# A change to a kernel

A Trainium2 kernel in Tile for eight cores. Each change is traced through the code before it is run; then its result is given, and at the end why.

## The inputs

From the reference program:

~~~python
kernel_name = 'mk_adj_ffn_d1_adj_r2_a5049e'
~~~

The reference program's inputs, by name, type and shape, before any split over the cores:

~~~text
x: bfloat16 [10000, 128]
adj: bfloat16 [10000, 10000]
L0_gnn_item_feat: bfloat16 [10000, 128]
L0_gnn_W_item: bfloat16 [128, 128]
L0_gnn_b_item: bfloat16 [128]
L0_gnn_W_user: bfloat16 [128, 128]
L0_gnn_b_user: bfloat16 [128]
L0_ffn_gate_w: bfloat16 [128, 8]
L0_ffn_gate_b: bfloat16 [8]
L0_ffn_W1: bfloat16 [8, 128, 256]
L0_ffn_b1: bfloat16 [8, 256]
L0_ffn_W2: bfloat16 [8, 256, 128]
L0_ffn_b2: bfloat16 [8, 128]
~~~

## The kernel

This version passes the check below.

~~~python
from concourse import mybir
BF = mybir.dt.bfloat16
F32 = mybir.dt.float32
U32 = mybir.dt.uint32
ALU = mybir.AluOpType
ACT = mybir.ActivationFunctionType
NBLK = 10
ROWS = 1250
QC = 2500
NB = 40
FS = 320
FO = 32
def input_shard_spec():
    ax = ("core_a", "core_b", "hbm")
    return {"x": (ax, None), "adj": (ax, None)}
def kernel(tc, ins, outs):
    nc = tc.nc
    adj, x, feat = ins["adj"], ins["x"], ins["L0_gnn_item_feat"]
    out = outs[0]
    with (
        tc.sbuf_pool(name="const", bufs=1) as cp,
        tc.sbuf_pool(name="tr", bufs=2) as tp,
        tc.sbuf_pool(name="work", bufs=2) as wp,
        tc.psum_pool(name="pagg", bufs=2) as pagg,
        tc.psum_pool(name="pmisc", bufs=2) as pm,
        tc.psum_pool(name="ph", bufs=2) as ph,
        tc.psum_pool(name="py", bufs=1) as py,
    ):
        nat = [cp.tile([128, 4, 2 * 32 * NB], BF, name=f"nat{i}") for i in range(3)]
        for n in nat:
            nc.gpsimd.memset(n[:, :, QC:], 0.0)
        F = cp.tile([128, NB, FS], BF, name="F")
        nc.gpsimd.memset(F[:, NB - 1, :], 0.0)
        nc.gpsimd.memset(F[:, :, FO - 1:FO], 1.0)
        nc.gpsimd.memset(F[:, :, FO + 256:FO + 257], 1.0)
        ones = cp.tile([128, 128], F32, name="ones")
        nc.gpsimd.memset(ones[:], 1.0)
        ident = cp.tile([128, 128], F32, name="ident")
        nc.gpsimd.affine_select(out=ident[:], in_=ones[:], pattern=[[-1, 128]], base=0,
                                channel_multiplier=1, compare_op=ALU.is_equal, fill=0.0)
        identb = cp.tile([128, 128], BF, name="identb")
        nc.vector.tensor_copy(out=identb[:], in_=ident[:])
        onesb = cp.tile([1, 128], BF, name="onesb")
        nc.vector.memset(onesb[:], 1.0)
        mhalf = cp.tile([128, 1], F32, name="mhalf")
        nc.gpsimd.memset(mhalf[:], -0.5)
        euler = cp.tile([128, 8], F32, name="euler")
        nc.gpsimd.memset(euler[:], 2.718281828459045)
        iota = cp.tile([128, 8], F32, name="iota")
        for e in range(8):
            nc.gpsimd.memset(iota[:, e:e + 1], float(e))
        def load_adj(blk):
            n = nat[blk % 3]
            for rr in range(4):
                r0 = blk * 128 + rr * 32
                nr = min(32, ROWS - r0)
                for g in range(4):
                    nc.sync.dma_start(out=n[g * 32:g * 32 + nr, rr, :QC], in_=adj[r0:r0 + nr, g * QC:(g + 1) * QC])
        def load_feat(g):
            src = feat[g * QC:(g + 1) * QC, :]
            nc.sync.dma_start(
                out=F[g * 32:g * 32 + 32, :NB - 1, FO:FO + 256],
                in_=src[:39 * 64, :].rearrange("(b i q) c -> i b (q c)", i=32, q=2))
            nc.sync.dma_start(
                out=F[g * 32:g * 32 + 2, NB - 1, FO:FO + 256],
                in_=src[39 * 64:, :].rearrange("(i q) c -> i (q c)", q=2))
        xs = cp.tile([128, NBLK, 128], BF, name="xs")
        nc.gpsimd.memset(xs[:, 9, :], 0.0)
        nc.scalar.dma_start(out=xs[:, :9, :], in_=x[:1152, :].rearrange("(b p) c -> p b c", p=128))
        nc.scalar.dma_start(out=xs[:96, 9, :], in_=x[1152:1248, :])
        nc.scalar.dma_start(out=xs[96:98, 9, :], in_=x[1248:1250, :])
        wi_n = cp.tile([128, 128], BF, name="wi_n")
        nc.scalar.dma_start(out=wi_n[:], in_=ins["L0_gnn_W_item"][:, :])
        wu_n = cp.tile([128, 128], BF, name="wu_n")
        nc.scalar.dma_start(out=wu_n[:], in_=ins["L0_gnn_W_user"][:, :])
        bu = cp.tile([1, 128], BF, name="bu")
        nc.scalar.dma_start(out=bu[:], in_=ins["L0_gnn_b_user"][None, :])
        bi = cp.tile([1, 128], BF, name="bi")
        nc.scalar.dma_start(out=bi[:], in_=ins["L0_gnn_b_item"][None, :])
        gb = cp.tile([1, 8], BF, name="gb")
        nc.scalar.dma_start(out=gb[:], in_=ins["L0_ffn_gate_b"][None, :])
        gw_b = cp.tile([128, 8], BF, name="gw_b")
        nc.scalar.dma_start(out=gw_b[:], in_=ins["L0_ffn_gate_w"][:, :])
        b1n = cp.tile([16, 128], BF, name="b1n")
        nc.scalar.dma_start(out=b1n[:], in_=ins["L0_ffn_b1"][:, :].rearrange("e (k h) -> (e k) h", k=2))
        b2 = cp.tile([8, 128], BF, name="b2")
        nc.scalar.dma_start(out=b2[:], in_=ins["L0_ffn_b2"][:, :])
        load_adj(0)
        for g in range(4):
            load_feat(g)
        load_adj(1)
        w1 = cp.tile([128, 8, 256], BF, name="w1")
        nc.sync.dma_start(out=w1[:], in_=ins["L0_ffn_W1"][:, :, :].rearrange("e d h -> d e h"))
        w2 = cp.tile([128, 16, 128], BF, name="w2")
        nc.sync.dma_start(out=w2[:], in_=ins["L0_ffn_W2"][:, :, :].rearrange("e (k h) d -> h (e k) d", k=2))
        pt = pm.tile([128, 512], F32, name="m")
        ptb = pt[:].bitcast(BF)
        nc.tensor.transpose(ptb[:, 0:128], wi_n[:], identb[:])
        wiT = cp.tile([128, 128], F32, name="wiT")
        nc.vector.tensor_copy(out=wiT[:], in_=ptb[:, 0:128])
        pt = pm.tile([128, 512], F32, name="m")
        ptb = pt[:].bitcast(BF)
        nc.tensor.transpose(ptb[:, 0:128], wu_n[:], identb[:])
        wuT = cp.tile([128, 128], BF, name="wuT")
        nc.vector.tensor_copy(out=wuT[:], in_=ptb[:, 0:128])
        pt = pm.tile([128, 512], F32, name="m")
        ptb = pt[:].bitcast(BF)
        nc.tensor.transpose(ptb[:, 0:16], b1n[:], identb[:16, :16])
        b1 = cp.tile([128, 16], F32, name="b1")
        nc.vector.tensor_copy(out=b1[:], in_=ptb[:, 0:16])
        pt = pm.tile([128, 512], F32, name="m")
        nc.tensor.matmul(pt[:, 0:128], lhsT=onesb[:], rhs=bi[:], start=True, stop=True)
        bib = cp.tile([128, 128], F32, name="bib")
        nc.vector.tensor_copy(out=bib[:], in_=pt[:, 0:128])
        pt = pm.tile([128, 512], F32, name="m")
        nc.tensor.matmul(pt[:, 0:8], lhsT=onesb[:], rhs=gb[:], start=True, stop=True)
        gbb = cp.tile([128, 8], F32, name="gbb")
        nc.vector.tensor_copy(out=gbb[:], in_=pt[:, 0:8])
        gw = cp.tile([128, 8], F32, name="gw")
        nc.vector.tensor_copy(out=gw[:], in_=gw_b[:])
        xnT = cp.tile([128, NBLK, 128], BF, name="xnT")
        for blk in range(NBLK):
            st = wp.tile([128, 6], F32, name="st1")
            nc.vector.bn_stats(out=st[:], in_=xs[:, blk, :])
            mv = wp.tile([128, 2], F32, name="mv1")
            nc.vector.bn_aggr(out=mv[:], in_=st[:])
            rs = wp.tile([128, 1], F32, name="rs1")
            nc.gpsimd.tensor_scalar(out=rs[:], in0=mv[:, 1:2], scalar1=1e-5, scalar2=None, op0=ALU.add)
            nc.gpsimd.tensor_tensor(out=rs[:], in0=rs[:], in1=mhalf[:], op=ALU.pow)
            xn = wp.tile([128, 128], BF, name="xn1")
            nc.vector.tensor_scalar(out=xn[:], in0=xs[:, blk, :], scalar1=mv[:, 0:1], scalar2=rs[:], op0=ALU.subtract, op1=ALU.mult)
            pt = pm.tile([128, 512], F32, name="m")
            ptb = pt[:].bitcast(BF)
            nc.tensor.transpose(ptb[:, 0:128], xn[:], identb[:])
            nc.scalar.copy(out=xnT[:, blk, :], in_=ptb[:, 0:128])
        outb = cp.tile([128, NBLK, 128], BF, name="outb")
        every = cp.tile([128, 8, NBLK, 128], BF, name="every")
        def stream(blk):
            n = nat[blk % 3]
            T = tp.tile([128, NB, 4, 32], U32, name="T")
            for rr in range(4):
                nc.vector.transpose(out=T[:, :, rr, :], in_=n[:, rr, :].bitcast(U32).rearrange("p (b i) -> p b i", i=32))
            Tb = T[:].rearrange("p b r j -> p b (r j)").bitcast(BF).rearrange("p b (u q) -> p b u q", q=2)
            P = pagg.tile([128, 512], F32, name="P")
            for b in range(NB):
                for q in range(2):
                    nc.tensor.matmul(
                        P[:, q:q + 129], lhsT=Tb[:, b, :, q], rhs=F[:, b, FO - 1 + q * 129:FO - 1 + q * 129 + 129],
                        start=(b == 0 and q == 0), stop=(b == NB - 1 and q == 1), skip_group_check=True)
            return P
        def post(blk, P):
            sa = wp.tile([128, 130], F32, name="sa")
            nc.scalar.copy(out=sa[:], in_=P[:, 0:130])
            s = wp.tile([128, 1], F32, name="s")
            nc.vector.tensor_add(out=s[:], in0=sa[:, 0:1], in1=sa[:, 129:130])
            p1 = pm.tile([128, 512], F32, name="m")
            nc.tensor.transpose(p1[:, 0:128], sa[:, 1:129], ident[:])
            aT = wp.tile([128, 128], F32, name="aT")
            nc.scalar.copy(out=aT[:], in_=p1[:, 0:128])
            p2 = pm.tile([128, 512], F32, name="m")
            nc.tensor.matmul(p2[:, 0:128], lhsT=xnT[:, blk, :], rhs=wuT[:], start=True, stop=False)
            nc.tensor.matmul(p2[:, 0:128], lhsT=onesb[:], rhs=bu[:], start=False, stop=False)
            nc.tensor.matmul(p2[:, 0:128], lhsT=aT[:], rhs=wiT[:], start=False, stop=True)
            t = wp.tile([128, 128], F32, name="t")
            nc.vector.scalar_tensor_tensor(out=t[:], in0=bib[:], scalar=s[:], in1=p2[:, 0:128], op0=ALU.mult, op1=ALU.add)
            x1 = wp.tile([128, 128], F32, name="x1")
            nc.vector.scalar_tensor_tensor(out=x1[:], in0=t[:], scalar=0.0, in1=xs[:, blk, :], op0=ALU.max, op1=ALU.add)
            st = wp.tile([128, 6], F32, name="st")
            nc.vector.bn_stats(out=st[:], in_=x1[:])
            mv = wp.tile([128, 2], F32, name="mv")
            nc.vector.bn_aggr(out=mv[:], in_=st[:])
            rs = wp.tile([128, 1], F32, name="rs")
            nc.gpsimd.tensor_scalar(out=rs[:], in0=mv[:, 1:2], scalar1=1e-5, scalar2=None, op0=ALU.add)
            nc.gpsimd.tensor_tensor(out=rs[:], in0=rs[:], in1=mhalf[:], op=ALU.pow)
            xn = wp.tile([128, 128], F32, name="xn")
            nc.vector.tensor_scalar(out=xn[:], in0=x1[:], scalar1=mv[:, 0:1], scalar2=rs[:], op0=ALU.subtract, op1=ALU.mult)
            p3 = pm.tile([128, 512], F32, name="m")
            nc.tensor.transpose(p3[:, 0:128], xn[:], ident[:])
            nT = wp.tile([128, 128], F32, name="nT")
            nc.vector.tensor_copy(out=nT[:], in_=p3[:, 0:128])
            nTb = wp.tile([128, 128], BF, name="nTb")
            nc.scalar.copy(out=nTb[:], in_=p3[:, 0:128])
            h1 = wp.tile([128, 16, 128], BF, name="h1")
            for c4 in range(4):
                hp = ph.tile([128, 4, 128], F32, name="hp")
                for k in range(4):
                    c = c4 * 4 + k
                    nc.tensor.matmul(hp[:, k, :], lhsT=w1[:, c // 2, (c % 2) * 128:(c % 2) * 128 + 128], rhs=nTb[:], start=True, stop=True)
                    nc.scalar.activation(out=h1[:, c, :], in_=hp[:, k, :], func=ACT.Gelu, bias=b1[:, c:c + 1])
            p4 = pm.tile([128, 512], F32, name="m")
            nc.tensor.matmul(p4[:, 0:8], lhsT=nT[:], rhs=gw[:], start=True, stop=True)
            lg = wp.tile([128, 8], F32, name="lg")
            nc.vector.tensor_add(out=lg[:], in0=p4[:, 0:8], in1=gbb[:])
            mx = wp.tile([128, 8], F32, name="mx")
            nc.vector.max(out=mx[:], in_=lg[:])
            ix = wp.tile([128, 8], U32, name="ix")
            nc.vector.max_index(out=ix[:], in_max=mx[:], in_values=lg[:])
            ixf = wp.tile([128, 2], F32, name="ixf")
            nc.gpsimd.tensor_copy(out=ixf[:], in_=ix[:, 0:2])
            z = wp.tile([128, 8], F32, name="z")
            nc.gpsimd.tensor_scalar(out=z[:], in0=lg[:], scalar1=mx[:, 0:1], scalar2=None, op0=ALU.subtract)
            ex = wp.tile([128, 8], F32, name="ex")
            nc.gpsimd.tensor_tensor(out=ex[:], in0=euler[:], in1=z[:], op=ALU.pow)
            sm = wp.tile([128, 1], F32, name="sm")
            nc.vector.tensor_reduce(out=sm[:], in_=ex[:], axis=mybir.AxisListType.X, op=ALU.add)
            ri = wp.tile([128, 1], F32, name="ri")
            nc.vector.reciprocal(out=ri[:], in_=sm[:])
            m0 = wp.tile([128, 8], F32, name="m0")
            nc.gpsimd.tensor_scalar(out=m0[:], in0=iota[:], scalar1=ixf[:, 0:1], scalar2=None, op0=ALU.is_equal)
            m1 = wp.tile([128, 8], F32, name="m1")
            nc.vector.scalar_tensor_tensor(out=m1[:], in0=iota[:], scalar=ixf[:, 1:2], in1=m0[:], op0=ALU.is_equal, op1=ALU.add)
            cw = wp.tile([128, 8], F32, name="cw")
            nc.vector.scalar_tensor_tensor(out=cw[:], in0=ex[:], scalar=ri[:], in1=m1[:], op0=ALU.mult, op1=ALU.mult)
            p5 = pm.tile([128, 512], F32, name="m")
            nc.tensor.transpose(p5[:8, 0:128], cw[:], ident[:])
            cT = wp.tile([8, 128], BF, name="cT")
            nc.scalar.copy(out=cT[:], in_=p5[:8, 0:128])
            p6 = pm.tile([128, 512], F32, name="m")
            nc.tensor.matmul(p6[:, 0:128], lhsT=cT[:], rhs=b2[:], start=True, stop=True)
            y = py.tile([128, 8, 128], F32, name="y")
            for e in range(8):
                for k in range(2):
                    nc.tensor.matmul(y[:, e, :], lhsT=h1[:, 2 * e + k, :], rhs=w2[:, 2 * e + k, :], start=(k == 0), stop=(k == 1))
            a0 = wp.tile([128, 128], F32, name="a0")
            nc.vector.tensor_add(out=a0[:], in0=x1[:], in1=p6[:, 0:128])
            zs = []
            for e in range(4, 8):
                z = wp.tile([128, 128], F32, name=f"z{e}")
                nc.scalar.activation(out=z[:], in_=y[:, e, :], func=ACT.Identity, scale=cw[:, e:e + 1])
                zs.append(z)
            nc.gpsimd.tensor_add(out=zs[0][:], in0=zs[0][:], in1=zs[1][:])
            nc.gpsimd.tensor_add(out=zs[2][:], in0=zs[2][:], in1=zs[3][:])
            nc.gpsimd.tensor_add(out=zs[0][:], in0=zs[0][:], in1=zs[2][:])
            for e in range(4):
                nc.vector.scalar_tensor_tensor(out=a0[:], in0=y[:, e, :], scalar=cw[:, e:e + 1], in1=a0[:], op0=ALU.mult, op1=ALU.add)
            nc.vector.tensor_add(out=outb[:, blk, :], in0=a0[:], in1=zs[0][:])
        def send(b0, nb_):
            with tc.collective(replica_groups=[list(range(8))], shared_outs=[every[:, :, b0:b0 + nb_, :]], sems=1) as cc:
                (recv,) = cc.sems
                inc = cc.remote_dma_broadcast_einops(
                    every[:, :, b0:b0 + nb_, :], outb[:, b0:b0 + nb_, :], remote_sem=recv, repeat="R p b f -> S p R b f")
                cc.wait_inc(recv, inc, acquire=[every[:, :, b0:b0 + nb_, :]])
        def store(b0, nb_):
            for r in range(8):
                if b0 + nb_ <= 9:
                    nc.sync.dma_start(
                        out=out[r * ROWS + b0 * 128:r * ROWS + (b0 + nb_) * 128, :].rearrange("(b p) c -> p b c", p=128),
                        in_=every[:, r, b0:b0 + nb_, :])
                else:
                    if nb_ > 1:
                        nc.sync.dma_start(
                            out=out[r * ROWS + b0 * 128:r * ROWS + 1152, :].rearrange("(b p) c -> p b c", p=128),
                            in_=every[:, r, b0:9, :])
                    nc.sync.dma_start(out=out[r * ROWS + 1152:r * ROWS + 1248, :], in_=every[:96, r, 9, :])
                    nc.sync.dma_start(out=out[r * ROWS + 1248:r * ROWS + 1250, :], in_=every[96:98, r, 9, :])
        prev = None
        for blk in range(NBLK):
            if blk + 2 < NBLK:
                load_adj(blk + 2)
            P = stream(blk)
            if prev is not None:
                post(*prev)
            prev = (blk, P)
        post(*prev)
        send(0, 10)
        store(0, 10)
~~~

## The check

Each version is built for the chip and then run in the instruction-level simulator with its race detector on. The run must end, and the outputs must be finite and agree with the reference within bounds. A version can fail by a data race, a semaphore race, a deadlock, NaN or inf, wrong values, a read of memory that it has not written, or a refusal by the build. The simulator fills memory that was never written with NaN and refuses most reads of bytes that still belong to an earlier tile. Tile gives a tile its slot at its first write; tiles of one tag take their slots in the order in which the code first writes them, while other ready work may be reordered; a deadlock over slots is found when the kernel is built.

## Change 1, to the kernel above

~~~diff
--- before.py
+++ after.py
@@ -20,7 +20,7 @@
     with (
         tc.sbuf_pool(name="const", bufs=1) as cp,
         tc.sbuf_pool(name="tr", bufs=2) as tp,
-        tc.sbuf_pool(name="work", bufs=2) as wp,
+        tc.sbuf_pool(name="work", bufs=3) as wp,
         tc.psum_pool(name="pagg", bufs=2) as pagg,
         tc.psum_pool(name="pmisc", bufs=2) as pm,
         tc.psum_pool(name="ph", bufs=2) as ph,
@@ -42,28 +42,42 @@
         nc.vector.tensor_copy(out=identb[:], in_=ident[:])
         onesb = cp.tile([1, 128], BF, name="onesb")
         nc.vector.memset(onesb[:], 1.0)
-        mhalf = cp.tile([128, 1], F32, name="mhalf")
+        mhalf = cp.tile([128, NBLK], F32, name="mhalf")
         nc.gpsimd.memset(mhalf[:], -0.5)
         euler = cp.tile([128, 8], F32, name="euler")
         nc.gpsimd.memset(euler[:], 2.718281828459045)
         iota = cp.tile([128, 8], F32, name="iota")
         for e in range(8):
             nc.gpsimd.memset(iota[:, e:e + 1], float(e))
-        def load_adj(blk):
+        NCH = 4
+        CB = NB // NCH
+        def load_adj(blk, ch):
             n = nat[blk % 3]
-            for rr in range(4):
-                r0 = blk * 128 + rr * 32
-                nr = min(32, ROWS - r0)
-                for g in range(4):
-                    nc.sync.dma_start(out=n[g * 32:g * 32 + nr, rr, :QC], in_=adj[r0:r0 + nr, g * QC:(g + 1) * QC])
-        def load_feat(g):
-            src = feat[g * QC:(g + 1) * QC, :]
-            nc.sync.dma_start(
-                out=F[g * 32:g * 32 + 32, :NB - 1, FO:FO + 256],
-                in_=src[:39 * 64, :].rearrange("(b i q) c -> i b (q c)", i=32, q=2))
-            nc.sync.dma_start(
-                out=F[g * 32:g * 32 + 2, NB - 1, FO:FO + 256],
-                in_=src[39 * 64:, :].rearrange("(i q) c -> i (q c)", q=2))
+            c0 = ch * CB * 64
+            w = min(CB * 64, QC - c0)
+            for g in range(4):
+                col = g * QC + c0
+                if blk < 9:
+                    nc.sync.dma_start(
+                        out=n[g * 32:g * 32 + 32, :, c0:c0 + w],
+                        in_=adj[blk * 128:blk * 128 + 128, col:col + w].rearrange("(r j) c -> j r c", j=32))
+                else:
+                    nc.sync.dma_start(
+                        out=n[g * 32:g * 32 + 32, 0:3, c0:c0 + w],
+                        in_=adj[1152:1248, col:col + w].rearrange("(r j) c -> j r c", j=32))
+                    nc.sync.dma_start(out=n[g * 32:g * 32 + 2, 3, c0:c0 + w], in_=adj[1248:1250, col:col + w])
+        def load_feat(ch):
+            b0 = ch * CB
+            b1_ = min(b0 + CB, NB - 1)
+            for g in range(4):
+                src = feat[g * QC:(g + 1) * QC, :]
+                nc.sync.dma_start(
+                    out=F[g * 32:g * 32 + 32, b0:b1_, FO:FO + 256],
+                    in_=src[b0 * 64:b1_ * 64, :].rearrange("(b i q) c -> i b (q c)", i=32, q=2))
+                if ch == NCH - 1:
+                    nc.sync.dma_start(
+                        out=F[g * 32:g * 32 + 2, NB - 1, FO:FO + 256],
+                        in_=src[39 * 64:, :].rearrange("(i q) c -> i (q c)", q=2))
         xs = cp.tile([128, NBLK, 128], BF, name="xs")
         nc.gpsimd.memset(xs[:, 9, :], 0.0)
         nc.scalar.dma_start(out=xs[:, :9, :], in_=x[:1152, :].rearrange("(b p) c -> p b c", p=128))
@@ -85,14 +99,11 @@
         nc.scalar.dma_start(out=b1n[:], in_=ins["L0_ffn_b1"][:, :].rearrange("e (k h) -> (e k) h", k=2))
         b2 = cp.tile([8, 128], BF, name="b2")
         nc.scalar.dma_start(out=b2[:], in_=ins["L0_ffn_b2"][:, :])
-        load_adj(0)
-        for g in range(4):
-            load_feat(g)
-        load_adj(1)
+        for ch in range(NCH):
+            load_adj(0, ch)
+            load_feat(ch)
         w1 = cp.tile([128, 8, 256], BF, name="w1")
-        nc.sync.dma_start(out=w1[:], in_=ins["L0_ffn_W1"][:, :, :].rearrange("e d h -> d e h"))
         w2 = cp.tile([128, 16, 128], BF, name="w2")
-        nc.sync.dma_start(out=w2[:], in_=ins["L0_ffn_W2"][:, :, :].rearrange("e (k h) d -> h (e k) d", k=2))
         pt = pm.tile([128, 512], F32, name="m")
         ptb = pt[:].bitcast(BF)
         nc.tensor.transpose(ptb[:, 0:128], wi_n[:], identb[:])
@@ -118,122 +129,187 @@
         nc.vector.tensor_copy(out=gbb[:], in_=pt[:, 0:8])
         gw = cp.tile([128, 8], F32, name="gw")
         nc.vector.tensor_copy(out=gw[:], in_=gw_b[:])
+        U = cp.tile([128, NBLK, 128], F32, name="U")
         xnT = cp.tile([128, NBLK, 128], BF, name="xnT")
+        mv1 = cp.tile([128, NBLK, 2], F32, name="mv1")
+        rs1 = cp.tile([128, NBLK], F32, name="rs1")
         for blk in range(NBLK):
             st = wp.tile([128, 6], F32, name="st1")
             nc.vector.bn_stats(out=st[:], in_=xs[:, blk, :])
-            mv = wp.tile([128, 2], F32, name="mv1")
-            nc.vector.bn_aggr(out=mv[:], in_=st[:])
-            rs = wp.tile([128, 1], F32, name="rs1")
-            nc.gpsimd.tensor_scalar(out=rs[:], in0=mv[:, 1:2], scalar1=1e-5, scalar2=None, op0=ALU.add)
-            nc.gpsimd.tensor_tensor(out=rs[:], in0=rs[:], in1=mhalf[:], op=ALU.pow)
-            xn = wp.tile([128, 128], BF, name="xn1")
-            nc.vector.tensor_scalar(out=xn[:], in0=xs[:, blk, :], scalar1=mv[:, 0:1], scalar2=rs[:], op0=ALU.subtract, op1=ALU.mult)
+            nc.vector.bn_aggr(out=mv1[:, blk, :], in_=st[:])
+        nc.gpsimd.tensor_scalar(out=rs1[:], in0=mv1[:, :, 1], scalar1=1e-5, scalar2=None, op0=ALU.add)
+        nc.gpsimd.tensor_tensor(out=rs1[:], in0=rs1[:], in1=mhalf[:], op=ALU.pow)
+        for b0 in range(0, NBLK, 4):
+            n4 = min(4, NBLK - b0)
             pt = pm.tile([128, 512], F32, name="m")
             ptb = pt[:].bitcast(BF)
-            nc.tensor.transpose(ptb[:, 0:128], xn[:], identb[:])
-            nc.scalar.copy(out=xnT[:, blk, :], in_=ptb[:, 0:128])
+            for blk in range(b0, b0 + n4):
+                xn = wp.tile([128, 128], BF, name="xn1")
+                nc.vector.tensor_scalar(out=xn[:], in0=xs[:, blk, :], scalar1=mv1[:, blk, 0:1], scalar2=rs1[:, blk:blk + 1],
+                                        op0=ALU.subtract, op1=ALU.mult)
+                nc.tensor.transpose(ptb[:, (blk - b0) * 128:(blk - b0 + 1) * 128], xn[:], identb[:])
+            nc.scalar.copy(out=xnT[:, b0:b0 + n4, :], in_=ptb[:, :n4 * 128])
+            pu = ph.tile([128, 4, 128], F32, name="hp")
+            for blk in range(b0, b0 + n4):
+                nc.tensor.matmul(pu[:, blk - b0, :], lhsT=onesb[:], rhs=bu[:], start=True, stop=False)
+                nc.tensor.matmul(pu[:, blk - b0, :], lhsT=xnT[:, blk, :], rhs=wuT[:], start=False, stop=True)
+            nc.scalar.copy(out=U[:, b0:b0 + n4, :], in_=pu[:, :n4, :])
         outb = cp.tile([128, NBLK, 128], BF, name="outb")
         every = cp.tile([128, 8, NBLK, 128], BF, name="every")
-        def stream(blk):
-            n = nat[blk % 3]
-            T = tp.tile([128, NB, 4, 32], U32, name="T")
-            for rr in range(4):
-                nc.vector.transpose(out=T[:, :, rr, :], in_=n[:, rr, :].bitcast(U32).rearrange("p (b i) -> p b i", i=32))
-            Tb = T[:].rearrange("p b r j -> p b (r j)").bitcast(BF).rearrange("p b (u q) -> p b u q", q=2)
-            P = pagg.tile([128, 512], F32, name="P")
-            for b in range(NB):
+        Ts, Ps = {}, {}
+        def transpose_unit(blk, ch):
+            if ch == 0:
+                Ts[blk] = tp.tile([128, NB, 4, 32], U32, name="T")
+            n = nat[blk % 3][:].bitcast(U32)
+            nc.vector.transpose(
+                out=Ts[blk][:, ch * CB:(ch + 1) * CB].rearrange("p b r j -> p r b j"),
+                in_=n[:, :, ch * CB * 32:(ch + 1) * CB * 32].rearrange("p r (b i) -> p r b i", i=32))
+        def stream_unit(blk, b0, n_):
+            if b0 == 0:
+                Ps[blk] = pagg.tile([128, 512], F32, name="P")
+            Tb = Ts[blk][:].rearrange("p b r j -> p b (r j)").bitcast(BF).rearrange("p b (u q) -> p b u q", q=2)
+            for b in range(b0, b0 + n_):
                 for q in range(2):
                     nc.tensor.matmul(
-                        P[:, q:q + 129], lhsT=Tb[:, b, :, q], rhs=F[:, b, FO - 1 + q * 129:FO - 1 + q * 129 + 129],
+                        Ps[blk][:, q:q + 129], lhsT=Tb[:, b, :, q], rhs=F[:, b, FO - 1 + q * 129:FO - 1 + q * 129 + 129],
                         start=(b == 0 and q == 0), stop=(b == NB - 1 and q == 1), skip_group_check=True)
-            return P
-        def post(blk, P):
-            sa = wp.tile([128, 130], F32, name="sa")
+        live = {}
+        def post_a(blk):
+            L = live[blk] = {}
+            W = lambda name, shape, dt=F32: wp.tile(shape, dt, name=name)
+            P = Ps[blk]
+            sa = W("sa", [128, 130])
             nc.scalar.copy(out=sa[:], in_=P[:, 0:130])
-            s = wp.tile([128, 1], F32, name="s")
-            nc.vector.tensor_add(out=s[:], in0=sa[:, 0:1], in1=sa[:, 129:130])
+            s = W("s", [128, 1])
+            nc.gpsimd.tensor_add(out=s[:], in0=sa[:, 0:1], in1=sa[:, 129:130])
+            V = W("V", [128, 128])
+            nc.gpsimd.tensor_scalar(out=V[:], in0=bib[:], scalar1=s[:], scalar2=None, op0=ALU.mult)
+            nc.gpsimd.tensor_add(out=V[:], in0=V[:], in1=U[:, blk, :])
+            yield
             p1 = pm.tile([128, 512], F32, name="m")
             nc.tensor.transpose(p1[:, 0:128], sa[:, 1:129], ident[:])
-            aT = wp.tile([128, 128], F32, name="aT")
+            aT = W("aT", [128, 128])
             nc.scalar.copy(out=aT[:], in_=p1[:, 0:128])
+            yield
             p2 = pm.tile([128, 512], F32, name="m")
-            nc.tensor.matmul(p2[:, 0:128], lhsT=xnT[:, blk, :], rhs=wuT[:], start=True, stop=False)
-            nc.tensor.matmul(p2[:, 0:128], lhsT=onesb[:], rhs=bu[:], start=False, stop=False)
-            nc.tensor.matmul(p2[:, 0:128], lhsT=aT[:], rhs=wiT[:], start=False, stop=True)
-            t = wp.tile([128, 128], F32, name="t")
-            nc.vector.scalar_tensor_tensor(out=t[:], in0=bib[:], scalar=s[:], in1=p2[:, 0:128], op0=ALU.mult, op1=ALU.add)
-            x1 = wp.tile([128, 128], F32, name="x1")
+            nc.tensor.matmul(p2[:, 0:128], lhsT=aT[:], rhs=wiT[:], start=True, stop=True)
+            t = W("t", [128, 128])
+            nc.vector.tensor_add(out=t[:], in0=p2[:, 0:128], in1=V[:])
+            x1 = L["x1"] = W("x1", [128, 128])
             nc.vector.scalar_tensor_tensor(out=x1[:], in0=t[:], scalar=0.0, in1=xs[:, blk, :], op0=ALU.max, op1=ALU.add)
-            st = wp.tile([128, 6], F32, name="st")
+            st = W("st", [128, 6])
             nc.vector.bn_stats(out=st[:], in_=x1[:])
-            mv = wp.tile([128, 2], F32, name="mv")
+            mv = W("mv", [128, 2])
             nc.vector.bn_aggr(out=mv[:], in_=st[:])
-            rs = wp.tile([128, 1], F32, name="rs")
+            yield
+            rs = W("rs", [128, 1])
             nc.gpsimd.tensor_scalar(out=rs[:], in0=mv[:, 1:2], scalar1=1e-5, scalar2=None, op0=ALU.add)
-            nc.gpsimd.tensor_tensor(out=rs[:], in0=rs[:], in1=mhalf[:], op=ALU.pow)
-            xn = wp.tile([128, 128], F32, name="xn")
-            nc.vector.tensor_scalar(out=xn[:], in0=x1[:], scalar1=mv[:, 0:1], scalar2=rs[:], op0=ALU.subtract, op1=ALU.mult)
+            nc.gpsimd.tensor_tensor(out=rs[:], in0=rs[:], in1=mhalf[:, 0:1], op=ALU.pow)
+            nm = W("nm", [128, 1])
+            nc.gpsimd.tensor_scalar(out=nm[:], in0=mv[:, 0:1], scalar1=rs[:], scalar2=-1.0, op0=ALU.mult, op1=ALU.mult)
+            yield
+            xn = W("xn", [128, 128])
+            nc.scalar.activation(out=xn[:], in_=x1[:], func=ACT.Identity, bias=nm[:], scale=rs[:])
+            yield
             p3 = pm.tile([128, 512], F32, name="m")
             nc.tensor.transpose(p3[:, 0:128], xn[:], ident[:])
-            nT = wp.tile([128, 128], F32, name="nT")
-            nc.vector.tensor_copy(out=nT[:], in_=p3[:, 0:128])
-            nTb = wp.tile([128, 128], BF, name="nTb")
-            nc.scalar.copy(out=nTb[:], in_=p3[:, 0:128])
-            h1 = wp.tile([128, 16, 128], BF, name="h1")
-            for c4 in range(4):
+            nT = W("nT", [128, 128])
+            nc.scalar.copy(out=nT[:], in_=p3[:, 0:128])
+            nTb = L["nTb"] = W("nTb", [128, 128], BF)
+            nc.gpsimd.tensor_copy(out=nTb[:], in_=nT[:])
+            yield
+            p4 = pm.tile([128, 512], F32, name="m")
+            nc.tensor.matmul(p4[:, 0:8], lhsT=nT[:], rhs=gw[:], start=True, stop=True)
+            lg = W("lg", [128, 8])
+            nc.vector.tensor_add(out=lg[:], in0=p4[:, 0:8], in1=gbb[:])
+            mx = W("mx", [128, 8])
+            nc.vector.max(out=mx[:], in_=lg[:])
+            ix = W("ix", [128, 8], U32)
+            nc.vector.max_index(out=ix[:], in_max=mx[:], in_values=lg[:])
+            yield
+            z = W("z", [128, 8])
+            nc.gpsimd.tensor_scalar(out=z[:], in0=lg[:], scalar1=mx[:, 0:1], scalar2=None, op0=ALU.subtract)
+            ex = L["ex"] = W("ex", [128, 8])
+            nc.gpsimd.tensor_tensor(out=ex[:], in0=euler[:], in1=z[:], op=ALU.pow)
+            ixf = L["ixf"] = W("ixf", [128, 2])
+            nc.gpsimd.tensor_copy(out=ixf[:], in_=ix[:, 0:2])
+            m0 = L["m0"] = W("m0", [128, 8])
+            nc.gpsimd.tensor_scalar(out=m0[:], in0=iota[:], scalar1=ixf[:, 0:1], scalar2=None, op0=ALU.is_equal)
+            yield
+        def post_b(blk):
+            L = live[blk]
+            W = lambda name, shape, dt=F32: wp.tile(shape, dt, name=name)
+            h1 = W("h1", [128, 16, 128], BF)
+            def ffn1(c4):
                 hp = ph.tile([128, 4, 128], F32, name="hp")
                 for k in range(4):
                     c = c4 * 4 + k
-                    nc.tensor.matmul(hp[:, k, :], lhsT=w1[:, c // 2, (c % 2) * 128:(c % 2) * 128 + 128], rhs=nTb[:], start=True, stop=True)
+                    nc.tensor.matmul(hp[:, k, :], lhsT=w1[:, c // 2, (c % 2) * 128:(c % 2) * 128 + 128], rhs=L["nTb"][:], start=True, stop=True)
+                for k in range(4):
+                    c = c4 * 4 + k
                     nc.scalar.activation(out=h1[:, c, :], in_=hp[:, k, :], func=ACT.Gelu, bias=b1[:, c:c + 1])
-            p4 = pm.tile([128, 512], F32, name="m")
-            nc.tensor.matmul(p4[:, 0:8], lhsT=nT[:], rhs=gw[:], start=True, stop=True)
-            lg = wp.tile([128, 8], F32, name="lg")
-            nc.vector.tensor_add(out=lg[:], in0=p4[:, 0:8], in1=gbb[:])
-            mx = wp.tile([128, 8], F32, name="mx")
-            nc.vector.max(out=mx[:], in_=lg[:])
-            ix = wp.tile([128, 8], U32, name="ix")
-            nc.vector.max_index(out=ix[:], in_max=mx[:], in_values=lg[:])
-            ixf = wp.tile([128, 2], F32, name="ixf")
-            nc.gpsimd.tensor_copy(out=ixf[:], in_=ix[:, 0:2])
-            z = wp.tile([128, 8], F32, name="z")
-            nc.gpsimd.tensor_scalar(out=z[:], in0=lg[:], scalar1=mx[:, 0:1], scalar2=None, op0=ALU.subtract)
-            ex = wp.tile([128, 8], F32, name="ex")
-            nc.gpsimd.tensor_tensor(out=ex[:], in0=euler[:], in1=z[:], op=ALU.pow)
-            sm = wp.tile([128, 1], F32, name="sm")
-            nc.vector.tensor_reduce(out=sm[:], in_=ex[:], axis=mybir.AxisListType.X, op=ALU.add)
-            ri = wp.tile([128, 1], F32, name="ri")
+            ffn1(0)
+            sm = W("sm", [128, 1])
+            nc.vector.tensor_reduce(out=sm[:], in_=L["ex"][:], axis=mybir.AxisListType.X, op=ALU.add)
+            ri = W("ri", [128, 1])
             nc.vector.reciprocal(out=ri[:], in_=sm[:])
-            m0 = wp.tile([128, 8], F32, name="m0")
-            nc.gpsimd.tensor_scalar(out=m0[:], in0=iota[:], scalar1=ixf[:, 0:1], scalar2=None, op0=ALU.is_equal)
-            m1 = wp.tile([128, 8], F32, name="m1")
-            nc.vector.scalar_tensor_tensor(out=m1[:], in0=iota[:], scalar=ixf[:, 1:2], in1=m0[:], op0=ALU.is_equal, op1=ALU.add)
-            cw = wp.tile([128, 8], F32, name="cw")
-            nc.vector.scalar_tensor_tensor(out=cw[:], in0=ex[:], scalar=ri[:], in1=m1[:], op0=ALU.mult, op1=ALU.mult)
+            m1 = W("m1", [128, 8])
+            nc.vector.scalar_tensor_tensor(out=m1[:], in0=iota[:], scalar=L["ixf"][:, 1:2], in1=L["m0"][:], op0=ALU.is_equal, op1=ALU.add)
+            cw = W("cw", [128, 8])
+            nc.vector.scalar_tensor_tensor(out=cw[:], in0=L["ex"][:], scalar=ri[:], in1=m1[:], op0=ALU.mult, op1=ALU.mult)
+            yield
+            ffn1(1)
+            yield
+            ffn1(2)
+            yield
+            ffn1(3)
             p5 = pm.tile([128, 512], F32, name="m")
             nc.tensor.transpose(p5[:8, 0:128], cw[:], ident[:])
-            cT = wp.tile([8, 128], BF, name="cT")
+            cT = W("cT", [8, 128], BF)
             nc.scalar.copy(out=cT[:], in_=p5[:8, 0:128])
+            yield
+            zs = []
+            def ffn2(half):
+                y = py.tile([128, 4, 128], F32, name=f"y{half}")
+                for k4 in range(4):
+                    e = half * 4 + k4
+                    for k in range(2):
+                        nc.tensor.matmul(y[:, k4, :], lhsT=h1[:, 2 * e + k, :], rhs=w2[:, 2 * e + k, :], start=(k == 0), stop=(k == 1))
+                return y
+            def scaled(y, e):
+                zt = W(f"z{e}", [128, 128])
+                nc.scalar.activation(out=zt[:], in_=y[:, e % 4, :], func=ACT.Identity, scale=cw[:, e:e + 1])
+                zs.append(zt)
+            add = lambda i, j: nc.gpsimd.tensor_add(out=zs[i][:], in0=zs[i][:], in1=zs[j][:])
+            ya = ffn2(0)
+            scaled(ya, 0)
+            scaled(ya, 1)
+            yield
+            yb = ffn2(1)
             p6 = pm.tile([128, 512], F32, name="m")
             nc.tensor.matmul(p6[:, 0:128], lhsT=cT[:], rhs=b2[:], start=True, stop=True)
-            y = py.tile([128, 8, 128], F32, name="y")
-            for e in range(8):
-                for k in range(2):
-                    nc.tensor.matmul(y[:, e, :], lhsT=h1[:, 2 * e + k, :], rhs=w2[:, 2 * e + k, :], start=(k == 0), stop=(k == 1))
-            a0 = wp.tile([128, 128], F32, name="a0")
-            nc.vector.tensor_add(out=a0[:], in0=x1[:], in1=p6[:, 0:128])
-            zs = []
-            for e in range(4, 8):
-                z = wp.tile([128, 128], F32, name=f"z{e}")
-                nc.scalar.activation(out=z[:], in_=y[:, e, :], func=ACT.Identity, scale=cw[:, e:e + 1])
-                zs.append(z)
-            nc.gpsimd.tensor_add(out=zs[0][:], in0=zs[0][:], in1=zs[1][:])
-            nc.gpsimd.tensor_add(out=zs[2][:], in0=zs[2][:], in1=zs[3][:])
-            nc.gpsimd.tensor_add(out=zs[0][:], in0=zs[0][:], in1=zs[2][:])
-            for e in range(4):
-                nc.vector.scalar_tensor_tensor(out=a0[:], in0=y[:, e, :], scalar=cw[:, e:e + 1], in1=a0[:], op0=ALU.mult, op1=ALU.add)
-            nc.vector.tensor_add(out=outb[:, blk, :], in0=a0[:], in1=zs[0][:])
+            scaled(ya, 2)
+            scaled(ya, 3)
+            nc.gpsimd.tensor_add(out=zs[0][:], in0=zs[0][:], in1=L["x1"][:])
+            add(0, 1)
+            yield
+            scaled(yb, 4)
+            scaled(yb, 5)
+            add(0, 2)
+            add(0, 3)
+            w = W("w", [128, 128])
+            nc.vector.tensor_add(out=w[:], in0=p6[:, 0:128], in1=zs[0][:])
+            yield
+            scaled(yb, 6)
+            scaled(yb, 7)
+            add(4, 5)
+            add(4, 6)
+            add(4, 7)
+            L["fin"] = (w, zs[4])
+            yield
+        def post_c(blk):
+            w, z4 = live[blk]["fin"]
+            nc.vector.tensor_add(out=outb[:, blk, :], in0=w[:], in1=z4[:])
         def send(b0, nb_):
             with tc.collective(replica_groups=[list(range(8))], shared_outs=[every[:, :, b0:b0 + nb_, :]], sems=1) as cc:
                 (recv,) = cc.sems
@@ -253,14 +329,31 @@
                             in_=every[:, r, b0:9, :])
                     nc.sync.dma_start(out=out[r * ROWS + 1152:r * ROWS + 1248, :], in_=every[:96, r, 9, :])
                     nc.sync.dma_start(out=out[r * ROWS + 1248:r * ROWS + 1250, :], in_=every[96:98, r, 9, :])
-        prev = None
-        for blk in range(NBLK):
-            if blk + 2 < NBLK:
-                load_adj(blk + 2)
-            P = stream(blk)
-            if prev is not None:
-                post(*prev)
-            prev = (blk, P)
-        post(*prev)
+        ET = mybir.EngineType
+        with tc.manual_schedule(engines={ET.PE, ET.DVE, ET.Activation, ET.Pool, ET.SP}):
+            for ch in range(NCH):
+                load_adj(1, ch)
+            nc.sync.dma_start(out=w1[:], in_=ins["L0_ffn_W1"][:, :, :].rearrange("e d h -> d e h"))
+            nc.sync.dma_start(out=w2[:], in_=ins["L0_ffn_W2"][:, :, :].rearrange("e (k h) d -> h (e k) d", k=2))
+            for ch in range(NCH):
+                load_adj(2, ch)
+            for ch in range(NCH):
+                transpose_unit(0, ch)
+            for k in range(NBLK + 2):
+                ga = post_a(k - 1) if 0 <= k - 1 < NBLK else None
+                gb_ = post_b(k - 2) if 0 <= k - 2 < NBLK else None
+                for sl in range(8):
+                    if k < NBLK:
+                        stream_unit(k, sl * 5, 5)
+                    if k + 1 < NBLK and sl % 2 == 0:
+                        transpose_unit(k + 1, sl // 2)
+                        if k + 3 < NBLK:
+                            load_adj(k + 3, sl // 2)
+                    if ga is not None:
+                        next(ga)
+                    if gb_ is not None:
+                        next(gb_)
+                if 0 <= k - 2 < NBLK:
+                    post_c(k - 2)
         send(0, 10)
         store(0, 10)
~~~

### Trace

1. The hunks in order.
 - `work` goes from `bufs=2` to `bufs=3`.
 - `mhalf` becomes [128, 10]. `load_adj` and `load_feat` are cut into four column chunks with new rearranged DMAs into `nat` and `F`.
 - The early loads become `load_adj(0, ch)` and `load_feat(ch)`. The loads of `w1` and `w2` move later.
 - Setup gains `U` [128,10,128] F32, `mv1` and `rs1`. Four transposes share one `m` bank, and `pu` uses tag `hp`.
 - `stream` splits into `transpose_unit` (4-D pattern) and `stream_unit`.
 - `post` becomes the generators `post_a` and `post_b` plus `post_c`, with new tags `V`, `nm`, `w`, `z0`..`z3`, `y0` and `y1`.
 - The main loop is emitted in `tc.manual_schedule`.

2. Adjacency chunks. `CB = 10`, so ch 0 has c0 = 0, w = 640, and ch 3 has c0 = 1920, w = min(640, 580) = 580, ending at 2500. Columns 2500..2559 keep the zeros of `memset(n[:, :, QC:], 0.0)`. `"(r j) c -> j r c"` sends row r*32+j to partition g*32+j, slot r, as before. Block 9 takes rows 1152..1247 into r = 0..2 and two rows into r = 3. The other r = 3 partitions of `nat[0]` hold block 6, which is written and finite, and they only reach rows never stored. In bounds.

3. Feature chunks. b ranges are 0..9, 10..19, 20..29 and 30..38, and the tail at b = 39 is loaded when ch = 3. All 39 full groups are covered once, from source rows b0*64 to b1_*64. The ones columns 31 and 288 lie outside FO..FO+255 and stay intact.

4. Does a load overwrite a `nat` tile still to be read? At trip k, `load_adj(k + 3, sl // 2)` writes `nat[k % 3]`. Its last readers are `transpose_unit(k, ...)` of trip k−1 (or the four before the loop for k = 0), earlier in program order, so the tracked WAR dependency orders them. The last trip with a load is k = 6, block 9, closed by `if k + 3 < NBLK`.

5. The transpose. Input is [128, 4, 10, 32] of U32 from columns ch*320; output is T[:, ch*10:(ch+1)*10] seen as p r b j. Innermost runs are 32 on both sides, so each 32×32 block lands where the per-`rr` form put it. The pattern has four dims with the partition; the Trainium skill gives an operand a 4-D layout and refuses nothing here on SBUF.

6. Generators. `post_a` has eight yields: V, aT, mv, nm, xn, nTb, ix, m0. `post_b` has eight: cw, three ffn1 steps (the last with cT), ya, yb, w, fin. `range(8)` calls each eight times, so no StopIteration occurs. `L["fin"]` is set before the eighth yield, and `post_c(k - 2)` follows it. `k` runs to 11, which finishes block 9.

7. Can the in-order emission deadlock over slots? Tag `m`, two slots, first-write order within a trip: p1 (sl 1), p2 (sl 2), p5 (sl 3), p3 (sl 5), p6 (sl 5), p4 (sl 6). p6 takes p5's slot, already read by the `cT` copy; p4 takes p3's slot, already read by `nT`. The next p1 needs the slot of p4 or of p6, read by `lg` and by `w` in sl 6. `hp` is consumed within each ffn1. `T(k+1)` needs the slot of `T(k-1)`, whose matmuls ended in trip k−1; `P(k+1)` needs `P(k-1)`, copied in trip k. `y0` and `y1` have their last reads in sl 5 and sl 7 of the trip that writes them. `x1`, `nTb`, `ex`, `ixf` and `m0` live across one trip boundary, and three slots suffice. Every slot wait points backward in the program, so there is no cycle.

8. PSUM. `P` 2, `m` 2, `hp` 2, `y0` 1, `y1` 1: eight banks. In `pu` and `y` each group closes before the next starts in the same bank, so a start that clears the bits costs no partial sum. Packed bf16 transposes accumulate nothing. GpSimd operands are `sa`, `bib`, `U`, `nT`, `mv`, `zs` and the like, all SBUF.

9. Arithmetic. U = bu + xn·wuT, V = s·bib + U, t = p2 + V. `nm` = −mean·rs, and Identity with `scale=rs`, `bias=nm` gives (x−mean)·rs. `zs[0]` collects z0..z3 and x1, `w` adds p6, and `zs[4]` collects z4..z7. The sum equals the old one. `mv1[:, :, 1]`, `rs1` and `mhalf` are all [128, 10].

10. `nc.scalar.copy(out=xnT[:, b0:b0 + n4, :], in_=ptb[:, :n4 * 128])` has a 3-D output and a 2-D input with equal element counts (512, 512, 256). Whether the builder demands equal shapes is not printed, so this stays a small open risk.

11. SBUF, because `bufs=3` multiplies every work tag. Const pool, bytes per partition, rounded to 32: `nat` 61,440; `F` 25,600; `ones`, `ident`, `identb` 1,280; `onesb` 256; `mhalf` 64; `euler`, `iota` 64; `xs` 2,560; `wi_n`, `wu_n` 512; `bu`, `bi` 512; `gb`, `gw_b` 64; `b1n`, `b2` 512; `w1`, `w2` 8,192; `wiT`, `wuT` 768; `b1` 64; `bib` 512; `gbb`, `gw` 64; `U` 5,120; `xnT` 2,560; `mv1`, `rs1` 160; `outb` 2,560; `every` 20,480. Sum 133,344. One-partition tiles still take their bytes on every partition.

12. `T` is 40·4·32·4 = 20,480, twice 40,960. Running total 174,304.

13. Work, one slot of each tag: `st1` 32, `xn1` 256, `sa` 544, `s` 32; `V`, `aT`, `t`, `x1`, `xn`, `nT`, `w` 3,584; `st`, `mv`, `rs`, `nm` 128; `nTb` 256; `lg`, `mx`, `ix`, `z`, `ex`, `ixf`, `m0` 224; `h1` 4,096; `sm`, `ri`, `m1`, `cw` 128; `cT` 256; `z0`..`z7` 4,096. Sum 13,632. Three slots make 40,896. Total 215,200.

14. The Trainium skill's SBUF page gives 224 KiB active less 16 KiB of DMA-descriptor scratch, about 208 KiB = 212,992 bytes. The total is 2,208 over. Is the padding the cause? Unrounded, a work slot shrinks by some 430 bytes at most, about 1,300 over three, and const by roughly 150. The sum stays near 213,750, still above.

15. Could tags share memory to save it? Tags here are by `name`: the passing code holds four tiles named z4..z7 at once with `bufs=2`, so those cannot be one tag. `st1` and `xn1` are setup-only but belong to the same open pool and keep their slots. With `bufs=2` the new tags would total 201,568 and fit; the third slot adds 13,632 and crosses the line.

16. Weighing. Order, slots, banks and values all close; the riskiest access among them, the `nat` reuse, closes at step 4. The space total exceeds the documented budget in both roundings, and that is met first, when pools are placed. The margin is about one percent of a limit given as approximate, so some doubt remains. The forecast is a refusal by the build for lack of SBUF.

Verdict before the run: the build refuses it (chance of passing: 38 in 100).

### Result

The version was refused by the build.

~~~text
ValueError: Not enough space for pool "work" with 39.9375 kb per partition, max_allocated=0 in MemoryType.SB. There was 37.625 kb per partition left
Pool allocated at kernel.py:30
~~~

## Trying a fix

Steps 11 to 14 found this. Pool "work" needs 39.9375 kb, the 40,896 bytes of step 13, while 37.625 kb was left: 2,368 bytes short. `h1`, 4,096 bytes a slot, lives within one trip, so two slots for it alone close the gap.

~~~diff
--- before.py
+++ after.py
@@ -22,4 +22,5 @@
         tc.sbuf_pool(name="tr", bufs=2) as tp,
         tc.sbuf_pool(name="work", bufs=3) as wp,
+        tc.sbuf_pool(name="hidden", bufs=2) as hid,
         tc.psum_pool(name="pagg", bufs=2) as pagg,
         tc.psum_pool(name="pmisc", bufs=2) as pm,
@@ -240,5 +241,5 @@
             L = live[blk]
             W = lambda name, shape, dt=F32: wp.tile(shape, dt, name=name)
-            h1 = W("h1", [128, 16, 128], BF)
+            h1 = hid.tile([128, 16, 128], BF, name="h1")
             def ffn1(c4):
                 hp = ph.tile([128, 4, 128], F32, name="hp")
~~~

`work` shrinks to 28,608 bytes and `hidden` takes 8,192: 36,800 together against 38,528 left. The first write of `h1` in a trip waits for the matmuls of two trips earlier, which stand before it in every engine's order, so no slot cycle arises. What remains is a second fault that the space error hid, such as the four-dim transpose or an ordering in the manual schedule; the trace found none. Chance of passing: 82 in 100.

The patched version passed the check.

The run confirms that the build places all the pools and that the values and orders agree in the check; the version was not run on a chip. The patch cures the fault, for the check. It gives up the third slot of `h1`, while the other work tags keep three. `z0`..`z7`, also used within one trip, could have moved instead. No run tested the other hunks of the change alone.

## Why change 1 failed

The rule is capacity: the padded sizes of a pool's tags, each times its slots, must fit what the other pools leave. The build enforces it, as the message shows, and the Trainium skill's SBUF page gives the approximate limit. Before the change `work` had `bufs=2` and fewer tags, and `const` had no `U`, `mv1` or `rs1` and a smaller `mhalf`.

On a chip. The build refuses this version, so no program exists and nothing reaches a chip.

The trace in hindsight. The forecast was right, and steps 11 to 14 decided it. In step 14, "The total is 2,208 over" holds against the approximate 212,992; the build's own excess is 2,368 bytes. "The sum stays near 213,750" is false: unrounded, a work slot shrinks by 228 bytes and `const` by 96, so the sum is 214,420. That does not alter the finding. The doubt of step 16, about a limit "given as approximate", is settled by the message. The open risk of step 10, the `xnT` copy, is settled too: the patched version keeps that line and passed. No run showed a second fault.

To carry over. When a change raises `bufs` on a pool with many tags, multiply the padded sum of all its tags by the new count and add the other pools before trusting the fit; a few large tiles can sit in a pool with fewer slots.
